# A change to a kernel

A Trainium2 kernel in raw Bass. Each change is traced through the code before it is run; then its result is given, and at the end why.

## The inputs

From the reference program:

~~~python
kernel_name = 'mk_early_fusion_embed_d1_tok_img1024_r4_9761e1'
~~~

The reference program's inputs, by name, type and shape:

~~~text
x: float32 [8, 5, 128, 128]
x_txt: int32 [8, 32]
L0_tok_W: float32 [320, 256]
L0_tok_gamma: float32 [256]
L0_txt_weight: float32 [32000, 256]
L0_attn_W_DKV: float32 [256, 64]
L0_attn_W_UK: float32 [64, 256]
L0_attn_W_UV: float32 [64, 256]
L0_attn_W_UQ: float32 [256, 256]
L0_attn_W_O: float32 [256, 256]
L0_ffn_Wr: float32 [8, 256]
L0_ffn_br: float32 [8]
L0_ffn_W1: float32 [8, 1024, 256]
L0_ffn_b1: float32 [8, 1024]
L0_ffn_W2: float32 [8, 256, 1024]
L0_ffn_b2: float32 [8, 256]
L0_ffn_gamma: float32 [256]
L0_ffn_beta: float32 [256]
~~~

## The kernel

This version passes the check below. Parts that the changes do not touch are left out, as marked.

~~~python
from contextlib import ExitStack
import concourse.bass as bass
from concourse import mybir
F32 = mybir.dt.float32
BF16 = mybir.dt.bfloat16
I32 = mybir.dt.int32
ALU = mybir.AluOpType
ACT = mybir.ActivationFunctionType
AX = mybir.AxisListType
P = 128
EPS = 1e-5
NEG = -1e30
def early_fusion_kernel(nc, x_patches, text_ids, tok_w, tok_gamma, table, w_dkv, w_uk, w_uv, w_uq, w_o,
                        w_router, b_router, w1, b1, w2, b2, gamma, beta, out):
    B, FEAT, NI = x_patches.shape
    D = tok_w.shape[1]
    V = table.shape[0]
    NT = text_ids.shape[0] * text_ids.shape[1] // B
    T = NI + NT
    LAT = w_dkv.shape[1]
    HD = 16
    H = D // HD
    E, FF = w1.shape[1], w1.shape[3]
    DC, FC = D // P, FF // P
    IT = NI // P
# ... lines 26 to 31 left out
    NCH, SLOTS = 64, 4
    CHUNK = V * D // P // NCH
    HH = H // 2
    RG = P // 32
    assert D == 256 and NI == 256 and T == 288 and H == 16 and P // HD == HH and NBLK % 2 == 1
    ctx = ExitStack()
    with ctx:
        def sb(name, shape, dt=F32):
            return ctx.enter_context(nc.sbuf_tensor(name, shape, dt))
        def sem(name):
            return ctx.enter_context(nc.semaphore(name))
        quad = ctx.enter_context(nc.psum_tensor("quad", [P, RG * 512], F32))
        b_score = [quad[:, r * 512:(r + 1) * 512] for r in range(RG)]
        bank = [ctx.enter_context(nc.psum_tensor(f"bank{i}", [P, 512], F32)) for i in range(RG, 8)]
        b_pv, b_proj, b_misc = bank[0:2], bank[2], bank[3]
# ... lines 47 to 49 left out
        wt_dram = nc.dram_tensor("pair_weights", [P, TOP * TILES], F32).ap()
        region = sb("region", [P, E * DC * FF + E * FC * D])
        w1_sb = region[:, 0:E * DC * FF].rearrange("p (e k f) -> p e k f", e=E, k=DC)
# ... lines 53 to 60 stand in the diff
        oo += IT * D
        n2_t = region[:, oo:oo + DC * NI].rearrange("p (k n) -> p k n", k=DC)
# ... lines 63 to 101 stand in the diff
            n = 1
            for d in shape:
                n *= d
# ... lines 105 to 111 left out
        ctx_txt = carve(P, 2, B, NT)
# ... lines 113 to 118 left out
        wuv_sb = carve(LAT, D)
        wr_sb = carve(P, DC, E)
        n_t = carve(P, DC, NI)
        c_t = carve(LAT, NI)
# ... lines 123 to 137 left out
        mv2 = sb("mv2", [P, IT, 2])
        vare2 = sb("vare2", [P, IT])
        rstd2 = sb("rstd2", [P, IT])
# ... lines 141 to 150 stand in the diff
        ones = sb("ones", [P, P])
        tid = sb("tid", [P, TT], I32)
# ... lines 153 to 162 stand in the diff
        s_tok, s_mv, s_rstd = sem("s_tok"), sem("s_mv"), sem("s_rstd")
# ... lines 164 to 181 stand in the diff
        FIRST = [EARLY + sum(ROUNDS[:b]) for b in range(B)]
        assert FIRST[B - 2] == NCH and len(ROUNDS) == B - 2
# ... lines 184 to 186 left out
                          ).then_inc(s_xt[par], 16)
            eng.dma_start(xt[0:KF[2][1], par, 2, :], x_patches[b, 2 * P:FEAT, :]).then_inc(s_xt[par], 16)
# ... lines 189 to 200 stand in the diff
        tmp = [work[:, 3888 + i * NV:3888 + (i + 1) * NV] for i in range(13)]
        keep = work[:, 5776:6032]
# ... lines 203 to 237 left out
        s_xg = [sem(f"s_xg{i}") for i in range(2)]
        s_xgt, s_xgte, s_w1, s_wcur, s_ht, s_w2, s_ys = (
            sem(f"s_{n}") for n in ("xgt", "xgte", "w1", "wcur", "ht", "w2", "ys"))
        s_yst = [sem(f"s_yst{i}") for i in range(2)]
        s_wg = [sem(f"s_wg{i}") for i in range(2)]
        s_g = [sem(f"s_g{i}") for i in range(GROUPS)]
        s_gb, s_acc, s_tw, s_wst, s_ost = (sem(f"s_{n}") for n in ("gb", "acc", "tw", "wst", "ost"))
        s_mvf, s_rf, s_zn, s_zg = (sem(f"s_{n}") for n in ("mvf", "rf", "zn", "zg"))
        s_zo = [sem(f"s_zo{i}") for i in range(GROUPS)]
        pref_ps, tot_ps, idx_ps = b_proj[:, 0:NV], b_proj[:, NV:2 * NV], b_misc[:, 0:2 * NBLK]
        hid, y_ps, xt_ps = (b_score[0:2], b_score[2:4]), (b_pv[0], b_proj), b_pv[1]
        def load_w1(sp, experts):
            for e in experts:
                sp.dma_start(w1_sb[:, e], w1[:, e]).then_inc(s_lw, 16)
        def load_w2(sp, first, last):
# ... lines 253 to 267 stand in the diff
            sp.dma_start(acc_dram[B * IT * P:TILES * P, :].rearrange("(i p) d -> p i d", p=P), n1[:]).then_inc(s_acc, 16)
            sp.wait_ge(s_n2st, 16 * (B + 1))
            sp.wait_ge(s_n2t, B + 1)
            sp.dma_start(gam, gamma.broadcast_to([P, D])).then_inc(s_gb, 16)
            sp.dma_start(bet, beta.broadcast_to([P, D])).then_inc(s_gb, 16)
# ... lines 273 to 276 left out
            sp.dma_start(b2_bc, b2.broadcast_to([P, E * D])).then_inc(s_b2, 16)
# ... lines 278 to 639 left out
        def _(sp):
# ... lines 641 to 659 left out
            def store_n2(b):
                sp.wait_ge(s_n2, b + 1)
                sp.dma_start(n2_dram[b * (IT * P):(b + 1) * (IT * P), :].rearrange("(i p) d -> p i d", p=P), n2
                             ).then_inc(s_n2st, 16)
                sp.dma_start(acc_dram[b * (IT * P):(b + 1) * (IT * P), :].rearrange("(i p) d -> p i d", p=P), n2
                             ).then_inc(s_acc, 16)
# ... lines 666 to 669 left out
            for b in range(B):
                at, end = min(FIRST[b] + SLOTS, NCH), min(FIRST[min(b + 1, B - 1)] + SLOTS, NCH)
# ... lines 672 to 675 left out
                    sp.wait_ge(s_tok, b + 2)
                    load_x(sp, b + 3)
# ... lines 678 to 699 stand in the diff
            nc.gpsimd.memset(neghalf[:], -0.5)
            nc.gpsimd.memset(eps[:], EPS)
            nc.gpsimd.memset(ident[:], 0.0)
            pool.drain()
            nc.gpsimd.affine_select(ident[:], ident[:], [[-1, P]], ALU.not_equal, 1.0, base=0, channel_multiplier=1
                                    ).then_inc(s_id, 1)
# ... lines 706 to 718 left out
            def split_values(b):
                pool.wait_ge(s_ve, b + 1)
# ... lines 721 to 728 left out
            nc.gpsimd.memset(zero1[:], 0.0)
            nc.gpsimd.memset(mx, 0.0).then_inc(s_mx, 1)
            nc.gpsimd.memset(tris, 0.0)
# ... lines 732 to 738 stand in the diff
            nc.gpsimd.affine_select(mask_ta[top], mask_ta[top], [[-1, 32]], ALU.is_ge, NEG, base=31, channel_multiplier=-1)
            pool.drain()
            nc.gpsimd.affine_select(mask_b[top], mask_b[top], [[32, RG], [-1, P]], ALU.not_equal, 1.0, base=0,
                                    channel_multiplier=1)
            pool.drain()
            nc.gpsimd.affine_select(mask_tb[top], mask_tb[top], [[-32, RG], [1, P]], ALU.not_equal, 1.0, base=-31,
                                    channel_multiplier=1)
# ... lines 746 to 761 left out
            for par in range(2):
                last = nc.gpsimd.memset(oz[:, par, HD * par:HD * par + HD], 1.0)
            last.then_inc(s_row, 1)
# ... lines 765 to 779 stand in the diff
                for j in range(TT):
                    nc.gpsimd.indirect_dma_start(emb[:, j, :], None, table,
                                                 bass.IndirectOffsetOnAxis(tid[:, j:j + 1], 0)).then_inc(s_emb, 16)
            for b in range(B):
# ... lines 784 to 788 left out
                    after_rstd(b - 1)
                if b + 2 <= B:
# ... lines 791 to 812 stand in the diff
        def _(act):
            def scan(c):
# ... lines 815 to 817 left out
            def norm_out(b):
                act.wait_ge(s_nt, b + 1)
                nc.scalar.activation(n_t[:].rearrange("p k n -> p (k n)"), b_proj[:], ACT.Copy).then_inc(s_nte, 1)
            def latent_out(b):
                act.wait_ge(s_c, b + 1)
                nc.scalar.activation(c_t[:], b_misc[0:LAT, 0:NI], ACT.Copy).then_inc(s_ce, 1)
            def queries_out(b, src):
                act.wait_ge(s_q, b + 1)
                act.wait_ge(s_row, 3)
                for par in range(2):
                    last = nc.scalar.activation(qz[:, b % 2, par].rearrange("p f q -> p (f q)"), src, ACT.Identity,
                                                bias=zero1[:, 0:1], scale=qsc[:, par:par + 1])
                last.then_inc(s_qe, 1)
            def keys_out(b, src):
                act.wait_ge(s_k, b + 1)
                for par in range(2):
                    nc.scalar.activation(kx[:, b % 2, par].rearrange("p f k -> p (f k)"), src, ACT.Identity,
                                         bias=rowm[:, par:par + 1], scale=rowc[:, par:par + 1])
# ... lines 836 to 843 left out
            def norm2_out(b):
                act.wait_ge(s_n2t, b + 1)
                nc.scalar.activation(n2_t.rearrange("p k n -> p (k n)"), b_proj[:], ACT.Copy).then_inc(s_n2te, 1)
# ... lines 847 to 861 left out
            for b in range(B):
                scans(b, 0, 1)
                if b >= 2:
                    norm2_out(b - 2)
                scans(b, 1, 4)
                if b + 1 <= B:
# ... lines 868 to 879 stand in the diff
                exps(b, 1)
                scans(b, 9, 10)
                if b + 1 < B:
                    keys_out(b + 1, b_proj[:])
                else:
                    act.wait_ge(s_k, B + 1)
# ... lines 886 to 922 stand in the diff
        @block.vector
        def _(dve):
# ... lines 925 to 953 left out
            def attention_norm(b, dst):
# ... lines 955 to 957 left out
                for i in range(IT):
                    last = nc.vector.tensor_scalar(dst[:, i, :], h_all[:, b * IT + i, :], mv[:, i, 0:1],
                                                   rstd[:, i:i + 1], ALU.subtract, ALU.mult)
# ... lines 961 to 967 stand in the diff
                    dve.wait_ge(s_mt, b)
                for half in range(2):
                    q = quad[:, half * 1024:half * 1024 + 1024]
                    if i == 0:
                        cols = mx[:, 0, :].rearrange("p (f r a z) -> p r f a z", f=2, r=RG, a=2)[
                            :, 2 * half:2 * half + 2, :, :, 0]
                        src = q.rearrange("p (r f a k) -> p r f a k", r=2, f=2, a=2)
                    else:
                        cols = mx[:, 1, :].rearrange("p (f r a z) -> p r f a z", f=2, r=RG, a=2)[
                            :, 2 * half:2 * half + 2, :, 2 - i, 0]
                        src = q.rearrange("p (r f k) -> p r f k", r=2, f=2)
                    nc.vector.tensor_reduce(cols, src, AX.X, ALU.max, negate=True).then_inc(s_max, 1)
# ... lines 980 to 985 left out
            def context(b, i, f):
                dve.wait_ge(s_pv, 6 * b + (6 if i else 2))
                if f == 0 and i == 0 and b:
                    dve.wait_ge(s_o, b)
                nc.vector.reciprocal(rs[:, f, :], b_pv[i][:, NI + f * P:NI + f * P + P])
                dve.drain()
                nc.vector.tensor_tensor(ctx_t[:, f, i * P:i * P + P], b_pv[i][:, f * P:f * P + P], rs[:, f, :], ALU.mult
                                        ).then_inc(s_cx, 1)
# ... lines 994 to 1016 left out
            def after_attention(b):
                dve.wait_ge(s_o, b + 1)
                for i in range(IT):
                    last = nc.vector.tensor_tensor(h_all[:, b * IT + i, :],
                                                   (b_pv[1] if b < B else b_misc)[:, i * D:i * D + D],
                                                   h_all[:, b * IT + i, :], ALU.add)
                last.then_inc(s_att, 1)
                dve.drain()
                for i in range(IT):
                    nc.vector.bn_stats(stats2[:, i, :], h_all[:, b * IT + i, :])
                dve.drain()
                for i in range(IT):
                    last = nc.vector.bn_aggr(mv2[:, i, :], stats2[:, i, :])
                last.then_inc(s_mv2, 1)
            def after_norm(b, dst):
                dve.wait_ge(s_rstd2, b + 1)
                if b and b < B:
                    dve.wait_ge(s_n2st, 16 * b)
                    dve.wait_ge(s_acc, 16 * b)
                    dve.wait_ge(s_n2t, b)
                for i in range(IT):
                    last = nc.vector.tensor_scalar(dst[:, i, :], h_all[:, b * IT + i, :], mv2[:, i, 0:1],
                                                   rstd2[:, i:i + 1], ALU.subtract, ALU.mult)
                last.then_inc(s_n2, 1)
            def router_logits(b):
                dve.wait_ge(s_lg, b + 1)
                for i in range(IT):
                    last = nc.vector.tensor_tensor(logit[:, b * IT + i, :],
                                                   (b_proj if b < B else b_misc)[:, i * E:i * E + E], br_bc[:], ALU.add)
                last.then_inc(s_lge, 1)
            dve.wait_ge(s_id, 1)
            strips = ident[:].rearrange("p (r a z) -> p a r z", r=RG, a=2)
            for par in range(2):
                nc.vector.tensor_reduce(rowm[:, par:par + 1], strips[:, 1 - par, :, 0], AX.X, ALU.add)
            nc.vector.tensor_reduce(halves[:], ident[:].rearrange("p (r a z) -> p a r z", r=RG, a=2), AX.X, ALU.add)
# ... lines 1052 to 1060 stand in the diff
            attention_norm(0, n1)
            embed_stats(1)
            embed_norm(1)
            values_out(0, b_score[1])
            attention_norm(1, n1)
            dve.wait_ge(s_mx, 1)
            dve.wait_ge(s_const, NCONST)
            for b in range(B):
# ... lines 1069 to 1084 left out
                if b:
                    context(b - 1, 1, 1)
                if b + 2 < B:
# ... lines 1088 to 1095 stand in the diff
                    quantise()
                if b:
# ... lines 1098 to 1145 stand in the diff
        @block.tensor
        def _(pe):
            pe.wait_ge(s_w, 16 * 3)
# ... lines 1149 to 1154 left out
            def norm_turned(b, src):
                pe.wait_ge(s_n1, b + 1)
                transposes(src, b_proj).then_inc(s_nt, 1)
# ... lines 1158 to 1164 left out
            def queries(b, dst):
# ... lines 1166 to 1170 left out
                last.then_inc(s_q, 1)
            def keys(b, dst):
                pe.wait_ge(s_ce, b + 1)
# ... lines 1174 to 1177 left out
            def values(b, dst):
                pe.wait_ge(s_ce, b + 1)
# ... lines 1180 to 1185 stand in the diff
                if b >= 2:
                    pe.wait_ge(s_ce, b)
# ... lines 1188 to 1193 left out
            def masks(half, cols, a, b, n):
                for c in range(RG):
                    for r in (2 * half, 2 * half + 1):
                        rows = slice(32 * r, 32 * r + 32)
                        nc.tensor.matmul(cols(b_score[r][32 * c:32 * c + 32, :]), a[rows, :],
                                         b[rows, c, None, :].broadcast_to([32, n, P]), start=True, stop=False,
                                         skip_group_check=True)
            def scores(b, i):
# ... lines 1202 to 1214 left out
                for f in range(2):
                    for par in (range(2) if i == 0 else (i - 1,)):
                        for r in range(RG):
                            rows = slice(32 * r, 32 * r + 32)
# ... lines 1219 to 1293 left out
            def project_out(b):
                pe.wait_ge(s_cx, 4 * b + 4)
                for i in range(IT):
                    for f in range(2):
                        last = nc.tensor.matmul(b_pv[1][:, i * D:i * D + D], ctx_t[:, f, i * P:i * P + P], wo_sb[:, f, :],
                                                start=(f == 0), stop=(f == 1))
                last.then_inc(s_o, 1)
            def norm2_turned(b):
                pe.wait_ge(s_n2, b + 1)
                pe.wait_ge(s_ke, min(b + 3, B + 1))
                if b == B - 1:
                    pe.wait_ge(s_lge, b)
                transposes(n2, b_proj).then_inc(s_n2t, 1)
            def router(b):
                pe.wait_ge(s_n2te, b + 1)
                for i in range(IT):
                    for k in range(DC):
                        last = nc.tensor.matmul(b_proj[:, i * E:i * E + E], n2_t[:, k, i * P:i * P + P],
                                                wr_sb[:, k, :], start=(k == 0), stop=(k == DC - 1))
                last.then_inc(s_lg, 1)
# ... lines 1314 to 1323 left out
            for b in range(B):
# ... lines 1325 to 1350 left out
                elif b + 2 == B:
                    pe.wait_ge(s_abs, 1)
                    pe.wait_ge(s_ce, B)
                    pe.wait_ge(s_hr, B)
                    nc.tensor.matmul(b_misc[:, 0:1], ones[:], psum_abs[:], start=True, stop=True).then_inc(s_scl, 1)
                turned_scores(b, 0)
                if b:
                    project_out(b - 1)
# ... lines 1359 to 1450 stand in the diff
            for i in range(IT):
                for k in range(DC):
# ... lines 1453 to 1456 left out
def kernel(**inputs):
# ... lines 1458 to 1462 left out
    B, C, HT, WD = x.shape
    p = 8
    rows, cols = HT // p, WD // p
    w1, w2 = np.asarray(inputs["L0_ffn_W1"]), np.asarray(inputs["L0_ffn_W2"])
    E, FF, D = w1.shape
# ... lines 1468 to 1493 left out
    T = rows * cols + np.asarray(inputs["x_txt"]).shape[1]
# ... lines 1495 to 1497 left out
~~~

## The check

Each version is built for the chip and then run in the instruction-level simulator with its race detector on. The run must end, and the outputs must be finite and agree with the reference within bounds. A version can fail by a data race, a semaphore race, a deadlock, NaN or inf, wrong values, a read of memory that it has not written, or a refusal by the build. The simulator fills memory that was never written with NaN and refuses most reads of bytes that still belong to an earlier tile.

## Change 1, to the kernel above

~~~diff
--- before.py
+++ after.py
@@ -53,8 +53,7 @@
         w2_sb = region[:, E * DC * FF:].rearrange("p (e c d) -> p e c d", e=E, c=FC)
         chunk = region[:, 0:SLOTS * CHUNK].rearrange("p (s c) -> p s c", s=SLOTS)
         o = E * DC * FF
-        q_text = region[:, o:o + 2 * B * NT].rearrange("p (f b t) -> p f b t", f=2, b=B)
-        oo = o + 2 * B * NT
+        oo = o
         vz = region[:, oo:oo + 8 * D].rearrange("p (s a k d) -> p s a k d", s=2, a=2, k=2)
         oo += 8 * D
         n2 = region[:, oo:oo + IT * D].rearrange("p (t d) -> p t d", t=IT)
@@ -63,39 +62,43 @@
         oo += DC * NI
         oz = region[:, oo:oo + 64].rearrange("p (a c) -> p a c", a=2)
         oo += 64
-        NTRI = 32 + 32 + RG * P + RG * P
-        tris_f = region[:, oo:oo + NTRI // 2]
-        tris = tris_f.bitcast(BF16)
-        oo += NTRI // 2
-        mask_a, mask_ta = tris[:, 0:32], tris[:, 32:64]
-        mask_b = tris[:, 64:64 + RG * P].rearrange("p (c k) -> p c k", c=RG)
-        mask_tb = tris[:, 64 + RG * P:NTRI].rearrange("p (c k) -> p c k", c=RG)
-        assert oo <= o + 2 * B * T
-        k_all = region[:, o + 2 * B * T:o + 4 * B * T].rearrange("p (f b t) -> p f b t", f=2, b=B)
-        v_all = region[:, o + 4 * B * T:o + 4 * B * T + B * 3 * D].rearrange("p (b k d) -> p b k d", b=B, k=3)
-        o += 4 * B * T + B * 3 * D
+        O_KEYS = 2 * FC * D
+        assert oo <= o + O_KEYS
+        o += O_KEYS
+        k_all = region[:, o:o + 2 * B * T].rearrange("p (f b t) -> p f b t", f=2, b=B)
+        o += 2 * B * T
+        v_all = region[:, o:o + B * 2 * D].rearrange("p (b k d) -> p b k d", b=B, k=2)
+        o += B * 2 * D
+        v_txt = region[:, o:o + B * 64].rearrange("p (b f z) -> p b f z", b=B, f=2)
+        o += B * 64
         hr = region[:, o:o + IT * D].rearrange("p (t d) -> p t d", t=IT)
+        o += IT * D
+        assert o <= E * DC * FF + (E - 1) * FC * D
         h_all = sb("h_all", [P, TILES, D])
         scratch = sb("scratch", [P, E * FF])
         qz = scratch[:, 0:8 * NI].rearrange("p (s a f q) -> p s a f q", s=2, a=2, f=2)
         kx = scratch[:, 8 * NI:16 * NI].rearrange("p (s a f k) -> p s a f k", s=2, a=2, f=2)
         o = 16 * NI
-        probs = scratch[:, o:o + 4 * 512].rearrange("p (s c) -> p s c", s=4)
-        o += 4 * 512
-        v_mask = scratch[:, o:o + 3 * 2 * D].rearrange("p (k a d) -> p k a d", k=3, a=2)
-        o += 3 * 2 * D
+        probs = scratch[:, o:o + 2 * RG * T].rearrange("p (s r c) -> p s r c", s=2, r=RG)
+        o += 2 * RG * T
         rs = scratch[:, o:o + 2 * P].rearrange("p (s q) -> p s q", s=2)
         o = -(-SLOTS * CHUNK // (DC * FF)) * DC * FF
-        O_TXT = o
-        q_txt = region[:, o:o + 2 * HH * B * NT].rearrange("p (f b s n) -> p f b s n", f=2, b=B, s=HH)
-        o += 2 * HH * B * NT
         O_PT = o
         pt = region[:, o:o + 12 * 512].rearrange("p (u c) -> p u c", u=12)
         o += 12 * 512
-        pt_txt = region[:, o:o + 2 * 2 * 3 * P].rearrange("p (f g c q) -> p f g c q", f=2, g=2, c=3)
-        o += 2 * 2 * 3 * P
-        mask_d = region[:, o:o + T // 2].bitcast(BF16)
-        assert o + T // 2 <= E * DC * FF
+        O_PTT = o
+        pt_txt = region[:, o:o + 2 * 2 * 512].rearrange("p (s h c) -> p s h c", s=2, h=2)
+        o += 2 * 2 * 512
+        ptx = region[:, o:o + 512]
+        o += 512
+        NTRI = 32 + 32 + RG * P + RG * P
+        tris_f = region[:, o:o + NTRI // 2]
+        tris = tris_f.bitcast(BF16)
+        o += NTRI // 2
+        mask_a, mask_ta = tris[:, 0:32], tris[:, 32:64]
+        mask_b = tris[:, 64:64 + RG * P].rearrange("p (c k) -> p c k", c=RG)
+        mask_tb = tris[:, 64 + RG * P:NTRI].rearrange("p (c k) -> p c k", c=RG)
+        assert o <= (E - 1) * DC * FF
         work = sb("work", [P, 6544])
         used = [0]
         def carve(rows, *shape):
@@ -141,10 +144,9 @@
         neghalf = sb("neghalf", [P, IT])
         eps = sb("eps", [P, IT])
         ident = sb("ident", [P, P])
-        ident_bf = sb("ident_bf", [P, P], BF16)
-        negm = sb("negm", [P, 4, 4])
-        psums = sb("psums", [P, 4, 4])
-        rsum = sb("rsum", [P, 4, 4])
+        negm = sb("negm", [P, 2, RG])
+        psums = sb("psums", [P, 2, RG])
+        rsum = sb("rsum", [P, 2, RG])
         part = sb("part", [P, NCH])
         psum_abs = sb("psum_abs", [P, 1])
         scl = sb("scl", [P, 4])
@@ -153,10 +155,11 @@
         logit = sb("logit", [P, TILES, E])
         rowm = sb("rowm", [P, 2])
         rowc = sb("rowc", [P, 2])
+        mine = sb("mine", [P, 2])
         qsc = sb("qsc", [P, 2])
         halves = sb("halves", [P, 8])
         zero1 = sb("zero1", [P, 1])
-        s_const, s_w, s_id, s_mask = sem("s_const"), sem("s_w"), sem("s_id"), sem("s_mask")
+        s_const, s_w, s_id = sem("s_const"), sem("s_w"), sem("s_id")
         s_chunk = [sem(f"s_chunk{i}") for i in range(SLOTS)]
         s_scan = [sem(f"s_scan{i}") for i in range(SLOTS)]
         s_xt = [sem(f"s_xt{i}") for i in range(2)]
@@ -164,18 +167,17 @@
         s_n1, s_nt, s_nte, s_c, s_ce = sem("s_n1"), sem("s_nt"), sem("s_nte"), sem("s_c"), sem("s_ce")
         s_q, s_qe, s_k, s_ke, s_v, s_ve = (sem(f"s_{n}") for n in ("q", "qe", "k", "ke", "v", "ve"))
         s_emb, s_abs, s_scl, s_sclr = sem("s_emb"), sem("s_abs"), sem("s_scl"), sem("s_sclr")
-        s_tq, s_gam, s_hr, s_row, s_mx = sem("s_tq"), sem("s_gam"), sem("s_hr"), sem("s_row"), sem("s_mx")
+        s_gam, s_hr, s_row, s_mx = sem("s_gam"), sem("s_hr"), sem("s_row"), sem("s_mx")
         s_vm, s_S, s_max, s_mt, s_qm, s_T, s_exp = (sem(f"s_{n}") for n in ("vm", "S", "max", "mt", "qm", "T", "exp"))
         s_pv, s_cx, s_o, s_att = (sem(f"s_{n}") for n in ("pv", "cx", "o", "att"))
         s_mv2, s_rstd2, s_n2, s_n2t, s_n2te, s_lg, s_lge, s_n2st = (
             sem(f"s_{n}") for n in ("mv2", "rstd2", "n2", "n2t", "n2te", "lg", "lge", "n2st"))
-        s_tvm, s_tS, s_tmax, s_texp, s_tP, s_tT, s_tte_d, s_tte_a, s_tpv, s_tcx = (
-            sem(f"s_t{n}") for n in ("vm", "S", "max", "exp", "P", "T", "te_d", "te_a", "pv", "cx"))
+        s_tS, s_tmax, s_texp, s_trs, s_tP, s_tT, s_ttx, s_tpv, s_tpx, s_tca, s_tcx = (
+            sem(f"s_t{n}") for n in ("S", "max", "exp", "rs", "P", "T", "tx", "pv", "px", "ca", "cx"))
+        s_tte = [sem(f"s_tte{i}") for i in range(2)]
         NCONST = 8 * 16
         SC = float(HD) ** -0.5
         block = ctx.enter_context(nc.Block())
-        TUNITS = 4
-        TLAG = 2
         EARLY = 8
         ROUNDS = (10, 10, 10, 10, 10, 6)
         ON_DVE = (1, 5)
@@ -189,12 +191,13 @@
         def b_emb(b):
             return b_pv[1] if b == 1 else b_misc
         NV = TILES * E
-        W1_EARLY = O_TXT // (DC * FF)
-        W1_TXT = range(W1_EARLY, O_PT // (DC * FF))
-        W1_MID = range(O_PT // (DC * FF), (O_PT + 12 * 512) // (DC * FF))
-        W2_EARLY = 2 * B * T // (FC * D)
-        W2_KEYS = 4 * B * T // (FC * D)
-        W2_VALUES = (4 * B * T + B * 3 * D) // (FC * D)
+        W1_EARLY = (*range(O_PT // (DC * FF)), E - 1)
+        W1_MID = range(O_PT // (DC * FF), O_PTT // (DC * FF))
+        W1_LATE = range(O_PTT // (DC * FF), E - 1)
+        W2_ROWS = O_KEYS // (FC * D)
+        W2_KEYS = (O_KEYS + 2 * B * T) // (FC * D)
+        TG = 4
+        turned_ps, turned_tx, ctx_ps = (b_pv[0], b_misc), b_proj, b_pv[1]
         one_slot = work[:, 0:2304].bitcast(BF16).rearrange("p (n s) -> p n s", n=TOP * TILES)
         one_blk = work[:, 2304:2304 + TOP * TILES * NBLK].bitcast(BF16).rearrange(
             "p (n a b) -> p n a b", n=TOP * TILES, a=2)
@@ -253,15 +256,16 @@
             for e in range(first, last):
                 sp.dma_start(w2_sb[:, e], w2[:, e]).then_inc(s_lw, 16)
         def tail_sp(sp):
-            sp.wait_ge(s_tS, TUNITS * B)
-            load_w1(sp, W1_TXT)
-            load_w2(sp, W2_EARLY, W2_KEYS)
-            sp.wait_ge(s_tvm, 2 * B)
-            load_w2(sp, W2_KEYS, W2_VALUES)
-            sp.wait_ge(s_tpv, 2 * B)
-            sp.wait_ge(s_tcx, 2 * B)
-            load_w1(sp, range(W1_MID[-1] + 1, E))
-            load_w2(sp, W2_VALUES, E)
+            sp.wait_ge(s_tS, 2 * B)
+            load_w2(sp, W2_ROWS, W2_KEYS)
+            sp.wait_ge(s_tpv, B)
+            sp.wait_ge(s_tpx, B // TG)
+            load_w1(sp, W1_LATE)
+            load_w2(sp, W2_KEYS, E - 1)
+            sp.wait_ge(s_lge, B)
+            sp.wait_ge(s_n2st, 16 * B)
+            sp.wait_ge(s_acc, 16 * B)
+            load_w2(sp, 0, W2_ROWS)
             sp.dma_start(b1_sb, b1).then_inc(s_lw, 16)
             sp.wait_ge(s_n2, B + 1)
             sp.dma_start(n2_dram[B * IT * P:, :].rearrange("(i p) d -> p i d", p=P), n1[:]).then_inc(s_n2st, 16)
@@ -678,22 +682,12 @@
                 load_chunks(min(at + 3, end), end)
             for s in range(SLOTS):
                 sp.wait_ge(s_scan[s], NCH // SLOTS)
-            load_w1(sp, range(W1_EARLY))
-            sp.wait_ge(s_mask, 1)
-            sp.wait_ge(s_qe, B + 1)
-            for hf in range(2):
-                for s in range(HH):
-                    r = slice(HD * s, HD * s + HD)
-                    sp.dma_start(q_txt[r, hf, :, s, :], q_text[r, hf]).then_inc(s_tq, 16)
+            load_w1(sp, W1_EARLY)
+            load_w2(sp, E - 1, E)
             store_n2(B - 2)
-            store_n2(B - 1)
             sp.wait_ge(s_pv, 6 * B)
             load_w1(sp, W1_MID)
-            sp.wait_ge(s_tq, 16 * 2 * HH)
-            sp.wait_ge(s_lge, B)
-            sp.wait_ge(s_n2st, 16 * B)
-            sp.wait_ge(s_acc, 16 * B)
-            load_w2(sp, 0, W2_EARLY)
+            store_n2(B - 1)
             tail_sp(sp)
         @block.gpsimd
         def _(pool):
@@ -732,7 +726,6 @@
             nc.gpsimd.memset(oz, 0.0)
             nc.gpsimd.memset(vz, 0.0)
             pool.drain()
-            nc.gpsimd.tensor_copy(ident_bf[:], ident[:])
             top = slice(0, 32)
             nc.gpsimd.affine_select(mask_a[top], mask_a[top], [[1, 32]], ALU.is_ge, NEG, base=0, channel_multiplier=-1)
             pool.drain()
@@ -765,15 +758,6 @@
             embed_rstd(1)
             norm_rstd(1)
             split_values(0)
-            nc.gpsimd.memset(mask_d[:], 0.0)
-            for j in range(4):
-                r = slice(NT * j, NT * j + NT)
-                pool.drain()
-                nc.gpsimd.affine_select(mask_d[r, :], mask_d[r, :], [[-1, T]], ALU.is_ge, NEG, base=NI,
-                                        channel_multiplier=1)
-            pool.drain()
-            nc.gpsimd.memset(v_mask, 0.0)
-            nc.gpsimd.memset(q_txt, 0.0).then_inc(s_mask, 1)
             def rows_of_table():
                 pool.wait_ge(s_const, NCONST)
                 pool.wait_ge(s_tok, B)
@@ -791,22 +775,19 @@
                     norm_rstd(b + 2)
                 if b + 1 < B:
                     split_values(b + 1)
+            def text_scale(b):
+                s = b % 2
+                for half in range(2):
+                    pool.wait_ge(s_trs, 2 * b + half + 1)
+                    for r in (2 * half, 2 * half + 1):
+                        last = nc.gpsimd.tensor_scalar(probs[:, s, r, :], probs[:, s, r, :], rsum[:, s, r:r + 1], None,
+                                                       ALU.mult)
+                    last.then_inc(s_tP, 1)
+            text_scale(0)
+            text_scale(1)
             after_rstd(B - 1)
-            def fill_v(b, hf, part):
-                if part == 0 and b:
-                    pool.wait_ge(s_tpv, 2 * (b - 1) + hf + 1)
-                par, (rows, kt) = part % 2, ((slice(0, P), slice(0, 2)), (slice(0, NT), slice(2, 3)))[part // 2]
-                return nc.gpsimd.tensor_copy(
-                    v_mask[rows, kt, par, hf * P:hf * P + P].rearrange("p k (j z) -> p k j z", z=32)[
-                        :, :, :, HD * par:HD * par + HD],
-                    v_all[rows, b, kt, hf * P:hf * P + P].rearrange("p k (j z) -> p k j z", z=32)[
-                        :, :, :, HD * par:HD * par + HD])
-            pool.wait_ge(s_ve, B + 2)
-            for b in range(B):
-                for hf in range(2):
-                    for part in range(4):
-                        c = fill_v(b, hf, part)
-                    c.then_inc(s_tvm, 1)
+            for b in range(2, B):
+                text_scale(b)
             after_rstd(B)
             tail_pool(pool)
         @block.scalar
@@ -868,12 +849,7 @@
                     norm_out(b + 1)
                     latent_out(b + 1)
                     scans(b, 4, 5)
-                    if b + 1 < B:
-                        queries_out(b + 1, b_proj[:])
-                    else:
-                        act.wait_ge(s_q, B + 1)
-                        nc.scalar.activation(q_text, b_proj[:].rearrange("p (f b n) -> p f b n", f=2, b=B),
-                                             ACT.Copy, scale=SC).then_inc(s_qe, 1)
+                    queries_out(b + 1, b_proj[:])
                 scans(b, 5, 7)
                 exps(b, 0)
                 scans(b, 7, 9)
@@ -886,37 +862,45 @@
                     nc.scalar.activation(k_all[:, :, :, NI:T], b_proj[:].rearrange("p (f b n) -> p f b n", f=2, b=B),
                                          ACT.Copy).then_inc(s_ke, 1)
                 exps(b, 2)
-            act.wait_ge(s_v, B + 1)
-            for i in range(2):
-                last = nc.scalar.activation(v_all[0:NT, 2 * i:2 * i + 2, 2, :],
-                                            b_score[i][0:NT, :].rearrange("p (k d) -> p k d", k=2), ACT.Copy)
-            last.then_inc(s_ve, 1)
-            norm2_out(B - 2)
+            def text_exp(b, half):
+                s = b % 2
+                act.wait_ge(s_tmax, 2 * b + half + 1)
+                if b >= 2:
+                    act.wait_ge(s_tT, 2 * (b - 2) + half + 1)
+                for r in (2 * half, 2 * half + 1):
+                    last = nc.scalar.activation(probs[:, s, r, :], b_score[r][:, 0:T], ACT.Exp, bias=negm[:, s, r:r + 1],
+                                                accum_out=psums[:, s, r:r + 1])
+                last.then_inc(s_texp, 1)
+            def text_turned_out(b):
+                act.wait_ge(s_tT, 2 * b + 2)
+                if b >= 2:
+                    act.wait_ge(s_tpv, b - 1)
+                nc.scalar.activation(pt_txt[:, b % 2, 1, :], turned_ps[1][:], ACT.Copy).then_inc(s_tte[1], 1)
+            def text_keys_out(g):
+                act.wait_ge(s_tT, 2 * TG * (g + 1))
+                if g:
+                    act.wait_ge(s_tpx, g)
+                nc.scalar.activation(ptx, turned_tx[:], ACT.Copy).then_inc(s_ttx, 1)
+            def text_context(g):
+                act.wait_ge(s_tpx, g + 1)
+                src = ctx_ps[:].rearrange("p (b f a q) -> p f b a q", b=TG, f=2, a=2)
+                for f in range(2):
+                    last = nc.scalar.activation(ctx_txt[:, f, TG * g:TG * g + TG, :], src[:, f, :, 0, :], ACT.Identity,
+                                                bias=zero1[:, 0:1], scale=mine[:, 0:1])
+                last.then_inc(s_tca, 1)
+            for b in range(B + 2):
+                if b < B:
+                    text_exp(b, 0)
+                    text_exp(b, 1)
+                if b == 0:
+                    norm2_out(B - 2)
+                if b and b % 2 == 0 and b <= B:
+                    text_turned_out(b - 1)
+                if b and b % TG == 0:
+                    text_keys_out(b // TG - 1)
+                if b % TG == 1 and b > 1:
+                    text_context(b // TG - 1)
             norm2_out(B - 1)
-            def text_body(b, cur, prev):
-                for u in range(TUNITS):
-                    if u % 2 == 0 and prev:
-                        v, hf = u + 1, u // 2
-                        act.wait_ge(s_tT, (b - 1) * TUNITS + v + 1)
-                        if b >= 2:
-                            act.wait_ge(s_tpv, 2 * (b - 2) + hf + 1)
-                        nc.scalar.activation(pt_txt[:, hf, 1, 0:2, :], b_pv[1][:, 0:2 * P].rearrange(
-                            "p (c q) -> p c q", c=2), ACT.Copy)
-                        nc.scalar.activation(pt_txt[0:NT, hf, 1, 2, :], b_pv[1][0:NT, 2 * P:3 * P], ACT.Copy
-                                             ).then_inc(s_tte_a, 1)
-                    if cur:
-                        act.wait_ge(s_tmax, b * TUNITS + u + 1)
-                        if b:
-                            act.wait_ge(s_tT, b * TUNITS + u - 3)
-                        nc.scalar.activation(probs[:, u, 0:T], b_score[u][:, 0:T], ACT.Exp, bias=negm[:, u, 0:1],
-                                             accum_out=psums[:, u, 0:1]).then_inc(s_texp, 1)
-                    if u % 2 == 1 and prev:
-                        hf = u // 2
-                        act.wait_ge(s_tpv, 2 * (b - 1) + hf + 1)
-                        nc.scalar.activation(ctx_txt[:, hf, b - 1, :], b_proj[:, NI + NT * hf:NI + NT * hf + NT],
-                                             ACT.Copy).then_inc(s_tcx, 1)
-            for b in range(B + 1):
-                text_body(b, b < B, b > 0)
             act.wait_ge(s_n2t, B + 1)
             nc.scalar.activation(n_t[:].rearrange("p k n -> p (k n)"), b_misc[:], ACT.Copy).then_inc(s_n2te, 1)
             tail_act(act)
@@ -961,7 +945,8 @@
                 last.then_inc(s_n1, 1)
             def values_out(b, src):
                 dve.wait_ge(s_v, b + 1)
-                nc.vector.tensor_copy(v_all[:, b, 0:2, :], src.rearrange("p (k d) -> p k d", k=2)).then_inc(s_ve, 1)
+                dst = v_all[:, b].rearrange("p k d -> p (k d)") if b < B else v_txt.rearrange("p b f z -> p (b f z)")
+                nc.vector.tensor_copy(dst, src).then_inc(s_ve, 1)
             def maxima(b, i):
                 dve.wait_ge(s_S, 3 * b + i + 1)
                 if i == 0 and b:
@@ -1052,9 +1037,9 @@
             dve.drain()
             nc.vector.tensor_scalar(rowc[:], rowm[:], -1.0, 1.0, ALU.mult, ALU.add).then_inc(s_row, 1)
             for par in range(2):
-                nc.vector.tensor_reduce(qsc[:, par:par + 1], halves[:, RG * par:RG * par + RG], AX.X, ALU.add)
-            dve.drain()
-            nc.vector.tensor_scalar(qsc[:], qsc[:], SC, None, ALU.mult).then_inc(s_row, 1)
+                nc.vector.tensor_reduce(mine[:, par:par + 1], halves[:, RG * par:RG * par + RG], AX.X, ALU.add)
+            dve.drain()
+            nc.vector.tensor_scalar(qsc[:], mine[:], SC, None, ALU.mult).then_inc(s_row, 1)
             embed_stats(0)
             dve.wait_ge(s_gam, 16)
             embed_norm(0)
@@ -1088,8 +1073,7 @@
                     embed_stats(b + 2)
                 if b:
                     after_attention(b - 1)
-                if b + 1 < B:
-                    values_out(b + 1, b_proj[:])
+                values_out(b + 1, b_proj[:])
                 if b + 2 < B:
                     embed_norm(b + 2)
                 elif b + 2 == B:
@@ -1098,48 +1082,53 @@
                     after_norm(b - 1, n2)
                 if b + 2 <= B:
                     attention_norm(b + 2, n1 if b + 2 < B else tern)
+            def text_maxima(b, half):
+                dve.wait_ge(s_tS, 2 * b + half + 1)
+                nc.vector.tensor_reduce(negm[:, b % 2, 2 * half:2 * half + 2],
+                                        quad[:, half * 1024:half * 1024 + 1024].rearrange("p (r c) -> p r c", r=2)[
+                                            :, :, 0:T], AX.X, ALU.max, negate=True).then_inc(s_tmax, 1)
+            def text_sums(b, half):
+                dve.wait_ge(s_texp, 2 * b + half + 1)
+                cols = slice(2 * half, 2 * half + 2)
+                nc.vector.reciprocal(rsum[:, b % 2, cols], psums[:, b % 2, cols]).then_inc(s_trs, 1)
+            def text_turned_out(b, half):
+                dve.wait_ge(s_tT, 2 * b + half + 1)
+                if b >= 2:
+                    dve.wait_ge(s_tpv, b - 1)
+                nc.vector.tensor_copy(pt_txt[:, b % 2, half, :], turned_ps[half][:]).then_inc(s_tte[half], 1)
+            def text_context(g):
+                dve.wait_ge(s_tca, g + 1)
+                src = ctx_ps[:].rearrange("p (b f a q) -> p f b a q", b=TG, f=2, a=2)
+                for f in range(2):
+                    dst = ctx_txt[:, f, TG * g:TG * g + TG, :]
+                    last = nc.vector.scalar_tensor_tensor(dst, src[:, f, :, 1, :], mine[:, 1:2], dst, ALU.mult, ALU.add)
+                last.then_inc(s_tcx, 1)
             context(B - 1, 0, 0)
-            dve.wait_ge(s_v, B + 1)
-            for i in range(2, 4):
-                last = nc.vector.tensor_copy(v_all[0:NT, 2 * i:2 * i + 2, 2, :],
-                                             b_score[i][0:NT, :].rearrange("p (k d) -> p k d", k=2))
-            last.then_inc(s_ve, 1)
             context(B - 1, 0, 1)
-            context(B - 1, 1, 0)
-            context(B - 1, 1, 1)
-            router_logits(B - 2)
-            after_attention(B - 1)
-            after_norm(B - 1, n2)
+            for b in range(B + 2):
+                if b < B:
+                    text_maxima(b, 0)
+                if 0 < b <= B:
+                    text_sums(b - 1, 1)
+                    text_turned_out(b - 1, 0)
+                if b < B:
+                    text_maxima(b, 1)
+                if b == 0:
+                    router_logits(B - 2)
+                    context(B - 1, 1, 0)
+                    context(B - 1, 1, 1)
+                if b < B:
+                    text_sums(b, 0)
+                if b == 1:
+                    after_attention(B - 1)
+                if 0 < b <= B and b % 2:
+                    text_turned_out(b - 1, 1)
+                if b == 2:
+                    after_norm(B - 1, n2)
+                if b % TG == 1 and b > 1:
+                    text_context(b // TG - 1)
+            after_attention(B)
             router_logits(B - 1)
-            def text_scale(b, u):
-                dve.wait_ge(s_texp, b * TUNITS + u + 1)
-                nc.vector.reciprocal(rsum[:, u, 0:1], psums[:, u, 0:1])
-                dve.drain()
-                nc.vector.tensor_scalar(probs[:, u, 0:T], probs[:, u, 0:T], rsum[:, u, 0:1], None, ALU.mult
-                                        ).then_inc(s_tP, 1)
-            def text_body(b, cur, prev):
-                for u in range(TUNITS):
-                    if (u == 1 and prev) or (u == 3 and cur):
-                        bb, v = (b - 1, 2) if u == 1 else (b, 0)
-                        hf = v // 2
-                        dve.wait_ge(s_tT, bb * TUNITS + v + 1)
-                        if bb:
-                            dve.wait_ge(s_tpv, 2 * (bb - 1) + hf + 1)
-                        nc.vector.tensor_copy(pt_txt[:, hf, 0, 0:2, :], b_pv[0][:, 0:2 * P].rearrange(
-                            "p (c q) -> p c q", c=2))
-                        nc.vector.tensor_copy(pt_txt[0:NT, hf, 0, 2, :], b_pv[0][0:NT, 2 * P:3 * P]
-                                              ).then_inc(s_tte_d, 1)
-                    if cur:
-                        dve.wait_ge(s_tS, b * TUNITS + u + 1)
-                        nc.vector.tensor_reduce(negm[:, u, 0:1], b_score[u][:, 0:T], AX.X, ALU.max, negate=True
-                                                ).then_inc(s_tmax, 1)
-                        if u > 0:
-                            text_scale(b, u - 1)
-                    if u == 0 and prev:
-                        text_scale(b - 1, TUNITS - 1)
-            for b in range(B + 1):
-                text_body(b, b < B, b > 0)
-            after_attention(B)
             after_norm(B, n1)
             router_logits(B)
             tail_dve(dve)
@@ -1180,6 +1169,14 @@
                 for t in range(IT):
                     last = nc.tensor.matmul(dst[:, t * D:t * D + D], c_t[:, t * P:t * P + P], wuv_sb[:],
                                             start=True, stop=True)
+                last.then_inc(s_v, 1)
+            def text_values():
+                pe.wait_ge(s_ce, B + 1)
+                strips_v = wuv_sb.rearrange("p (f r z) -> p r f z", f=2, r=RG)
+                for b in range(B):
+                    for r in range(RG):
+                        last = nc.tensor.matmul(b_proj[32 * r:32 * r + 32, b * 64:b * 64 + 64], c_t[:, b * NT:b * NT + NT],
+                                                strips_v[:, r], start=True, stop=True)
                 last.then_inc(s_v, 1)
             def embed(b, tiles):
                 pe.wait_ge(s_xt[b % 2], b // 2 * 32 + 32)
@@ -1359,92 +1356,114 @@
                 pe.wait_ge(s_qe, b + 2)
                 if b + 1 < B:
                     values(b + 1, b_proj)
+                else:
+                    text_values()
                 turned_scores(b, 1)
-                if b + 1 < B:
-                    pe.wait_ge(s_ve, b + 2)
+                pe.wait_ge(s_ve, b + 2)
                 keys(b + 1, b_proj)
                 weigh(b, 0, 0)
                 turned_scores(b, 2)
                 weigh(b, 0, 1)
                 weigh(b, 1, 0)
-            pe.wait_ge(s_exp, 6 * B)
-            for i, bk in enumerate(b_score):
-                for j in range(2):
-                    b = 2 * i + j
-                    last = nc.tensor.matmul(bk[0:NT, j * D:j * D + D], c_t[:, b * NT:b * NT + NT], wuv_sb[:],
-                                            start=True, stop=True)
-            last.then_inc(s_v, 1)
+            def text_scores(b, half):
+                if b:
+                    pe.wait_ge(s_texp, 2 * (b - 1) + half + 1)
+                else:
+                    pe.wait_ge(s_exp, 6 * B - 1 + half)
+                    pe.wait_ge(s_qe, B + 1)
+                    pe.wait_ge(s_ke, B + 1)
+                groups = (2 * half, 2 * half + 1)
+                for c in range(RG):
+                    for r in groups:
+                        rows = slice(32 * r, 32 * r + 32)
+                        nc.tensor.matmul(b_score[r][32 * c:32 * c + 32, NI:T], mask_a[rows, :],
+                                         mask_b[rows, RG - 1, P - NT:P], start=True, stop=False, skip_group_check=True)
+                for f in range(2):
+                    for par in range(2):
+                        for r in groups:
+                            rows = slice(32 * r, 32 * r + 32)
+                            c = 2 * f + par
+                            last = nc.tensor.matmul(b_score[r][32 * c:32 * c + 32, 0:T],
+                                                    qz[rows, 0, par, f, NT * b:NT * b + NT], k_all[rows, f, b, :],
+                                                    start=False, stop=True, skip_group_check=True)
+                last.then_inc(s_tS, 1)
+            def text_turn(b, half):
+                pe.wait_ge(s_tP, 2 * b + half + 1)
+                if b:
+                    pe.wait_ge(s_tte[half], b)
+                elif half == 0:
+                    pe.wait_ge(s_cx, 4 * (B - 1) + 2)
+                    pe.wait_ge(s_lge, B - 1)
+                if b and b % TG == 0 and half == 1:
+                    pe.wait_ge(s_ttx, b // TG)
+                for i in range(2):
+                    src = probs[:, b % 2, 2 * half + i, :]
+                    for kt in range(2):
+                        last = nc.tensor.transpose(turned_ps[half][:, kt * NI + i * P:kt * NI + i * P + P],
+                                                   src[:, kt * P:kt * P + P], ident[:])
+                if half == 1:
+                    at = b % TG * P
+                    last = nc.tensor.transpose(turned_tx[:, at:at + P], probs[:, b % 2, :, NI:T], ident[:])
+                last.then_inc(s_tT, 1)
+            def text_weigh(b):
+                for half in range(2):
+                    pe.wait_ge(s_tte[half], b + 1)
+                if b % TG == 0:
+                    if b:
+                        pe.wait_ge(s_tcx, b // TG)
+                    else:
+                        pe.wait_ge(s_att, B)
+                for kt in range(2):
+                    for f in range(2):
+                        for r in range(RG):
+                            src = pt_txt[:, b % 2, r // 2, kt * NI + r % 2 * P + f * 2 * NT:kt * NI + r % 2 * P + (f + 1) * 2 * NT]
+                            at = (b % TG * 2 + f) * 2 * NT
+                            last = nc.tensor.matmul(ctx_ps[32 * r:32 * r + 32, at:at + 2 * NT],
+                                                    v_all[:, b, kt, f * P + 32 * r:f * P + 32 * r + 32], src,
+                                                    start=(b % TG == kt == f == 0), stop=False, skip_group_check=True)
+                last.then_inc(s_tpv, 1)
+            def text_weigh_text(g):
+                pe.wait_ge(s_ttx, g + 1)
+                for j in range(TG):
+                    for f in range(2):
+                        for r in range(RG):
+                            rows = slice(32 * r, 32 * r + 32)
+                            at = (2 * j + f) * 2 * NT
+                            last = nc.tensor.matmul(ctx_ps[rows, at:at + 2 * NT], v_txt[rows, TG * g + j, f, :],
+                                                    ptx[rows, at:at + 2 * NT], start=False, stop=True,
+                                                    skip_group_check=True)
+                last.then_inc(s_tpx, 1)
             weigh(B - 1, 1, 1)
+            text_scores(0, 0)
+            text_scores(0, 1)
             weigh_later(B - 1, 0)
             weigh_later(B - 1, 1)
             norm2_turned(B - 2)
             router(B - 2)
-            project_out(B - 1)
-            norm2_turned(B - 1)
-            router(B - 1)
-            pe.wait_ge(s_n2te, B)
-            pe.wait_ge(s_mask, 1)
-            pe.wait_ge(s_tq, 16 * 2 * HH)
-            def text_scores(b, u):
-                if b:
-                    pe.wait_ge(s_texp, b * TUNITS + u - 3)
-                elif u == 0:
-                    pe.wait_ge(s_ve, B + 2)
-                hf = u // 2
-                bk = b_score[u]
-                nc.tensor.matmul(bk[:, 0:T], ident_bf[:], mask_d[:], start=True, stop=False, skip_group_check=True)
-                nc.tensor.matmul(bk[:, 0:T], q_txt[:, hf, b, 4 * (u % 2):4 * (u % 2) + 4, :].rearrange("p s n -> p (s n)"),
-                                 k_all[:, hf, b, :], start=False, stop=True, skip_group_check=True).then_inc(s_tS, 1)
-            def text_turn(b, u):
-                pe.wait_ge(s_tP, b * TUNITS + u + 1)
-                n = b * (TUNITS // 2) + u // 2
-                if n:
-                    pe.wait_ge(s_tte_d if u % 2 == 0 else s_tte_a, n)
-                elif u == 0:
-                    pe.wait_ge(s_cx, 4 * B)
-                else:
-                    pe.wait_ge(s_att, B)
-                bk = b_pv[u % 2]
-                nc.tensor.transpose(bk[:, 0:P], probs[:, u, 0:P], ident[:])
-                nc.tensor.transpose(bk[:, P:2 * P], probs[:, u, P:2 * P], ident[:])
-                nc.tensor.transpose(bk[0:NT, 2 * P:3 * P], probs[:, u, NI:T], ident[:]).then_inc(s_tT, 1)
-            def text_weigh_values(b, hf):
-                pe.wait_ge(s_tte_d, b * 2 + hf + 1)
-                pe.wait_ge(s_tte_a, b * 2 + hf + 1)
-                pe.wait_ge(s_tvm, b * 2 + hf + 1)
-                if b:
-                    pe.wait_ge(s_tcx, 2 * (b - 1) + hf + 1)
-                for kt in range(3):
-                    n = P if kt < 2 else NT
-                    for par in range(2):
-                        for j in range(4):
-                            h = 2 * j + par
-                            last = nc.tensor.matmul(
-                                b_proj[32 * j:32 * j + 32, NI + NT * hf:NI + NT * hf + NT],
-                                v_mask[0:n, kt, par, hf * P + 32 * j:hf * P + 32 * j + 32],
-                                pt_txt[0:n, hf, h // 4, kt, NT * (h % 4):NT * (h % 4) + NT],
-                                start=(kt == 0 and par == 0), stop=(kt == 2 and par == 1), skip_group_check=True)
-                last.then_inc(s_tpv, 1)
-            def text_body(b, cur, prev):
-                for u in range(TUNITS):
-                    if u % 2 == 1 and prev:
-                        text_weigh_values(b - 1, u // 2)
-                    if cur:
-                        text_scores(b, u)
-                    if u < TLAG and prev:
-                        text_turn(b - 1, TUNITS - TLAG + u)
-                    if u >= TLAG and cur:
-                        text_turn(b, u - TLAG)
-            for b in range(B + 1):
-                text_body(b, b < B, b > 0)
-            pe.wait_ge(s_tcx, 2 * B)
-            pe.wait_ge(s_lge, B)
+            for b in range(1, B + 2):
+                if b < B:
+                    text_scores(b, 0)
+                if b >= 2:
+                    text_weigh(b - 2)
+                if b <= B:
+                    text_turn(b - 1, 0)
+                if b < B:
+                    text_scores(b, 1)
+                if b <= B:
+                    text_turn(b - 1, 1)
+                if b == 1:
+                    project_out(B - 1)
+                if b % TG == 1 and b > 1:
+                    text_weigh_text(b // TG - 1)
+            pe.wait_ge(s_tcx, B // TG)
             for i in range(TT):
                 for f in range(2):
                     last = nc.tensor.matmul(b_misc[:, i * D:i * D + D],
                                             ctx_txt[:, f, i * PB:i * PB + PB, :].rearrange("p b n -> p (b n)"),
                                             wo_sb[:, f, :], start=(f == 0), stop=(f == 1))
             last.then_inc(s_o, 1)
+            norm2_turned(B - 1)
+            router(B - 1)
             pe.wait_ge(s_n2, B + 1)
             transposes(n1, b_misc).then_inc(s_n2t, 1)
             pe.wait_ge(s_n2te, B + 1)
~~~

### Trace

1. Hunks in order.
- Region and scratch layout: `q_text`, `q_txt`, `mask_d`, `v_mask` go. `vz/n2/n2_t/oz` sit under `O_KEYS`. `k_all`, two-tile `v_all`, new `v_txt` and `hr` follow. `probs` is reshaped, `pt_txt` and `tris` are re-placed, and `ptx` is new.
- Small tiles: `negm/psums/rsum` become `[P,2,RG]`; `mine` is new; `ident_bf` goes.
- Semaphores: `s_mask`, `s_tq`, `s_tvm` and the old pair `s_tte_d/a` go; `s_trs, s_ttx, s_tpx, s_tca, s_tte[2]` come.
- Weight ranges, `tail_sp` and the sync queue: new load order.
- Pool: `text_scale`. ACT: text queries go to `qz`; exp, turned, keys and context copies. DVE: maxima, sums, copies. PE: `text_values`, `text_scores`, `text_turn`, `text_weigh`, `text_weigh_text`.

2. Sizes. ROUNDS has six entries, so B=8; NT=32, T=288, IT=2, TT=2, TILES=18. `13*NV` from 3888 to 5776 fits E=8. The old scratch sum 4096+2048+1536+256=7936 <= E*FF suggests FF=1024, FC=8, so an expert is 2048 floats in each half. The old assert `O_TXT+4096+6144+1536+144 <= 16384` limits the chunk end to 4096.

3. W2 half. 2048+512+512+64=3136 <= O_KEYS=4096. `k_all` 4096..8704, `v_all` ..12800, `v_txt` ..13312, `hr` ..13824 <= 14336. W1 half with O_PT=4096: `pt` ..10240, `pt_txt` ..12288, `ptx` ..12800, `tris` ..13344 <= 14336. Scratch: 4096+2304+256. All asserts hold and nothing overlaps.

4. Loads against readers. W1_EARLY=(0,1,7): chunks are scanned, and 7 holds nothing. W1_MID=2..4 is `pt`, after `s_pv` 48. W1_LATE=5,6 is `pt_txt`, `ptx`, `tris`, after `s_tpv` 8 and `s_tpx` 2, which follow every mask matmul on PE. W2 2..3 is keys only, after `s_tS` 16. W2 4..6 (key tail, values, `hr`) comes after `s_tpv/s_tpx`. W2 0..1 (`n2`, `n2_t`, `vz`) comes after `s_lge` 8, `s_n2st` and `s_acc` 128. Loads remain 8+8, so the `s_lw` total is unchanged; its waits are left out.

5. Text values. `text_values` gives `b_proj[32r+n, 64b+32f+z]` = value of token n, feature 128f+32r+z. It starts after `s_qe` 9, when `queries_out(8)` has read `b_proj`. DVE copies to `v_txt` with `s_ve` 9, and PE waits `s_ve, b + 2` = 9 before `keys(8)`. Repeated start=True clears only bits, and nothing accumulates there.

6. Queries. `queries_out(8)` writes `qz[:, 0]`. Are batch 6's reads done? `s_q` 9 is issued by PE in iteration 7, after batch 6's scores, and the Trainium skill (TensorE page) has matmuls complete in program order. Closed. `mine` is written before a drain and the `qsc` increment; ACT waits `s_row` 3.

7. Mask. For i > 0, `mask_a[i,m]` is NEG for m<i and `mask_b[i,3,96+k]` is 1 at k=i. The product is NEG for key k > query m, which is causal. `start=True` on columns 256..287 clears the whole bank in quadrant c (the PSUM page), so the score matmul overwrites 0..255 and adds on 256..287. Each bank r is used by one row tile only.

8. Does the weighing index agree? Score partition is 32c+n with c=2f+par. Transposes go to column `kt*256+i*128`; `text_weigh` reads `kt*256 + r%2*128 + f*64`, 64 columns = (par,n), with V strip `f*128+32r`. `ptx[32r+k,128j+32c+n]` meets `v_txt[32r+k]`. Output column (2j+f)*64+32a+q matches `"p (b f a q)"`, and `mine` selects a. `start=(b % TG == kt == f == 0)` is true once per quadrant per group; other columns find clear bits and overwrite, then kt=1 and the text keys add. `text_weigh_text` has row tile r writing quadrant r of a single bank: the measured collision is for one bank x quadrant, although AWS's guide is stricter and speaks of the bank. These quadrants are disjoint.

9. First trips. DVE contexts (7,0,*) give `s_cx` 30. PE `text_scores(0,0/1)` wait `s_exp` 47/48. DVE maxima(0,0),(0,1) need `s_tS` 1,2, available before `weigh_later`. ACT exp(0,*) then `norm2_out(6)`; PE router(6); DVE `router_logits(6)`, contexts (7,1,*), sums(0,0). PE iteration 1: scores(1,0) on `s_texp` 1; turn(0,0) on `s_tP` 1, `s_cx` 30, `s_lge` 7; scores(1,1); turn(0,1) on `s_tP` 2, from sums(0,1) in DVE iteration 1; `project_out(7)` on `s_cx` 32. DVE `after_attention(7)` then copies (0,1). No cycle.

10. Iteration 2. `text_weigh(0)` waits `s_tte` 1,1 and `s_att` 8, so `b_pv[1]` has been read. Pool does `text_scale(1)`, then `after_rstd(7)`, whose `s_mv2` came from DVE iteration 1; `after_norm(7)` in iteration 2 is met, with `s_n2t` 7 and store 6 already issued.

11. Middle, b=4/5. turn(4,1) waits `s_ttx` 1, from ACT iteration 4 after `s_tT` 8. `text_weigh_text(0)` closes iteration 5; ACT context on `s_tpx` 1, DVE context on `s_tca` 1, and `text_weigh(4)` in iteration 6 waits `s_tcx` 1. ACT and DVE never read `ctx_ps` together.

12. Is `s_tte[1]` raised by two engines out of order? DVE serves b even, ACT b odd. ACT for b=1 waits `s_tT` 4, raised by turn(1,1), which waited `s_tte[1]` 1. The order alternates strictly.

13. `text_exp(b,0)` waits only `s_tT` 2(b-2)+1, yet turn(b-2,1) reads `probs[:, b%2, :, NI:T]`, groups 0 and 1 included. Is that a write-after-read race? `text_exp(b,0)` also waits `s_tmax` 2b+1, fed by scores(b,0), which PE issues one iteration after turn(b-2,1). In-order matmul completion covers the read. Closed. For `rsum`, sums(b) wait exp(b), which waits turn(b-2), which waits Pool's scale.

14. Last trips. Iteration 8: turn(7,*) and ACT keys_out(1) on `s_tT` 16. Iteration 9: weigh(7), weigh_text(1), contexts. PE waits `s_tcx` 2 and projects into `b_misc`, whose last reader raised `s_tte[1]` 8. Then `norm2_turned(7)` uses `b_proj`, already read by `s_ttx` 2. DVE does `after_attention(8)` on `s_o` 9, then `router_logits(7)`. ACT's `norm2_out(7)` follows its loop. Pool's `after_rstd(8)` follows its scales. All counts are reached.

15. Legality. Pool touches only SBUF. DVE `scalar_tensor_tensor` has one PSUM tensor. ACT reads PSUM with SBUF scalars. New forms are the strided stationary operand `probs[:, b%2, :, NI:T]` into a 2-D output and the 3-D `strips_v[:, r]`; both are plain start-plus-step patterns with 128 and 64 elements. The Trainium skill does not say how a builder checks their rank. This stays a small refusal risk.

16. Weighing: no ordering or value fault is found. The riskiest access is ACT's overwrite of `probs` against turn(b-2,1), closed by `act.wait_ge(s_tmax, 2 * b + half + 1)` through PE order. A pass is forecast; leftover risk is the strided transpose operand and the lines left out.

Verdict before the run: it passes the check (chance of passing: 77 in 100).

### Result

The version was refused by the build.

~~~text
AssertionError: matmul: the stationary operand (lhsT) lowers to [[8192, 128], [288, 4], [1, 32]], which must be a [K, M] pattern with exactly one free dimension (got 3 dims including the partition dim); slice or rearrange lhsT so its free dims merge (the compiler back end: "RHS AP can only have one free dimension")
  line 1515, in kernel: early_fusion_kernel(nc, out=out, **aps)
  line 1135, in early_fusion_kernel: @block.tensor
  line 1453, in _: text_turn(b - 1, 1)
  line 1406, in text_turn: last = nc.tensor.transpose(turned_tx[:, at:at + P], probs[:, b % 2, :, NI:T], ident[:])
~~~

## Trying a fix

Step 15 of the trace named the fault as its small refusal risk: `probs[:, b % 2, :, NI:T]` lowers to `[288, 4], [1, 32]`, two free dimensions for `lhsT`. A repair can give each transpose one 32-column group; `strips_v[:, r]` is a moving operand and stays.

~~~diff
--- before.py
+++ after.py
@@ -1404,5 +1404,7 @@
                 if half == 1:
                     at = b % TG * P
-                    last = nc.tensor.transpose(turned_tx[:, at:at + P], probs[:, b % 2, :, NI:T], ident[:])
+                    for r in range(RG):
+                        last = nc.tensor.transpose(turned_tx[32 * r:32 * r + 32, at:at + P], probs[:, b % 2, r, NI:T],
+                                                   ident[:])
                 last.then_inc(s_tT, 1)
             def text_weigh(b):
~~~

Each transpose now has a contiguous `[128, 32]` stationary operand and writes partitions 32r to 32r+31, exactly where `ptx[32r+k, 128j+32c+n]` is expected. The last of the four raises `s_tT`, so no count changes. Nothing accumulates in `turned_tx`, so cleared bits do no harm. The risks are a transpose whose output starts at a nonzero quadrant, and faults in `text_weigh` or `text_weigh_text`, which the refusal hid. Chance of passing: 77 in 100.

The patched version was refused by the build.

~~~text
DOES NOT COMPILE: (Matmult: I-5793)Source Kernel "kernel:"File "kernel.py",line 1407 [INTERNAL_ERROR] [NCC_IBIR151] PSUM partition on transpose matrix multiplication outputs must be 0, got partition 32 instead!
[cut]
~~~

### A second try, on top of the first

The run shows that the first fault is gone: the stationary operands are accepted, and a fault of the first patch now shows. `NCC_IBIR151` says that a transpose matmul must write from PSUM partition 0; the message is cut after that. The second of the four new transposes, r = 1, starts at `32 * r` = 32. The text keys of group r must land on partitions 32r, because `v_txt[rows, ...]` and `ptx[rows, ...]` share those rows, so the output place has to stay. A repair can supply the same turn without transpose mode. An ordinary matmul does: `probs` as `lhsT` and `ident` as the moving operand give `probs.T`, and `text_values` already writes `b_proj[32 * r:32 * r + 32, ...]` that way. The other printed transposes in `text_turn` write all partitions from 0.

~~~diff
--- before.py
+++ after.py
@@ -1405,6 +1405,6 @@
                     at = b % TG * P
                     for r in range(RG):
-                        last = nc.tensor.transpose(turned_tx[32 * r:32 * r + 32, at:at + P], probs[:, b % 2, r, NI:T],
-                                                   ident[:])
+                        last = nc.tensor.matmul(turned_tx[32 * r:32 * r + 32, at:at + P], probs[:, b % 2, r, NI:T],
+                                                ident[:], start=True, stop=True)
                 last.then_inc(s_tT, 1)
             def text_weigh(b):
~~~

The matmul has K = 128, M = 32 and N = 128, a form whose output may start at any quadrant. Each product is a finite probability times one or zero, so the value is kept within the bounds. `start=True` clears only bits, so the columns of earlier batches in `turned_tx` survive, and `s_tT` still rises once per half. What remains is a fault in the weighing, the load order or the left-out lines that both refusals hid. Chance of passing: 80 in 100.

The patched version passed the check.

The run confirms that ordinary matmuls on `ident[:]` place each group where `ptx` and `v_txt` need it, and that no fault in the weighing or load order made the check fail; the patched version was not run on a chip. The patch cures the fault for the check. It gives up one transpose for four matmuls, and keeps the semaphores, their counts and the rest of the change.

## Why change 1 failed

Two rules of the build decide the case, both taken from its messages: outside the DoubleRow modes, a stationary operand has exactly one free dimension once its free dims have merged, and a float32 transpose like this one writes PSUM from partition 0. Before the change, `probs[:, u, NI:T]` was a slice of one row, and `bk[0:NT, 2 * P:3 * P]` started at partition 0. An ordinary matmul is not bound by the second rule, as `text_values` shows with its outputs at `32 * r`.

On a chip. The build refuses this version, so no program exists and nothing reaches a chip.

The trace in hindsight. Step 15 went wrong. It named the operand, then called it a small risk because "both are plain start-plus-step patterns with 128 and 64 elements". That the builder would take such a pattern as a stationary operand was assumed, not computed from `"p (s r c) -> p s r c"` with `RG * T`. The passing kernel also hinted at the limit: `q_txt[...].rearrange("p s n -> p (s n)")` and `ctx_txt[...].rearrange("p b n -> p (b n)")` both flatten the stationary operand to one free dimension.

The other operand named there, `strips_v[:, r]`, is the moving one. The build got past it, since `text_values` is issued earlier in the same PE body, and the patched version passes with it unchanged. Step 16 kept the transpose operand only as leftover risk and ranked an ordering question above it.

To carry over. When a change passes a slice of a wider tile as the stationary operand of a matmul or transpose outside the DoubleRow modes, write out its step and count pairs: if two free dimensions of more than one element remain, and the outer step differs from the inner step times the inner count, they do not merge and this builder refuses it. For a float32 transpose on PE like this one, check too that its output starts at PSUM partition 0; where it does not, an ordinary matmul with the identity is one cure, as here.
